# A change to a kernel

A Trainium2 kernel in raw Bass. Each change is traced through the code before it is run; then its result is given, and at the end why.

## The inputs

The reference program's inputs, by name, type and shape:

~~~text
x: float32 [16, 64, 256]
ctx_2048: float32 [16, 64, 256]
L0_xattn_wq: float32 [256, 256]
L0_xattn_bq: float32 [256]
L0_xattn_wkv: float32 [512, 256]
L0_xattn_bkv: float32 [512]
L0_xattn_wp: float32 [256, 256]
L0_xattn_bp: float32 [256]
L0_ffn_gate_weight: float32 [8, 256]
L0_ffn_gate_w: float32 [8, 176, 256]
L0_ffn_up_w: float32 [8, 176, 256]
L0_ffn_down_w: float32 [8, 256, 176]
L0_ffn_sh_gate_w: float32 [352, 256]
L0_ffn_sh_up_w: float32 [352, 256]
L0_ffn_sh_down_w: float32 [256, 352]
L1_xattn_Wq: float32 [256, 2048]
L1_xattn_Wk: float32 [256, 2048]
L1_xattn_Wv: float32 [256, 2048]
L1_xattn_Wo: float32 [2048, 256]
L1_ffn_W: float32 [256, 256]
L1_ffn_b: float32 [256]
L1_ffn_lora_A: float32 [8, 16, 256]
L1_ffn_lora_B: float32 [8, 256, 16]
L1_ffn_gate_w: float32 [8, 256]
L1_ffn_gate_b: float32 [8]
L2_xattn_Wh: float32 [2, 128, 128]
L2_xattn_wg_w: float32 [256, 256]
L2_xattn_wo_w: float32 [256, 256]
L2_xattn_gn_gamma: float32 [256]
L2_xattn_gn_beta: float32 [256]
L2_ffn_Wg: float32 [256, 8]
L2_ffn_W1: float32 [8, 256, 704]
L2_ffn_W3: float32 [8, 256, 704]
L2_ffn_W2: float32 [8, 704, 256]
L3_ffn_W_q: float32 [256, 128]
L3_ffn_keys: float32 [2, 64, 64]
L3_ffn_down_embed: float32 [512, 256]
L3_ffn_up_embed: float32 [512, 256]
L3_ffn_gate_w: float32 [256, 1024]
L3_ffn_up_w: float32 [256, 1024]
L3_ffn_down_w: float32 [1024, 256]
~~~

## The kernel

This version passes the check below. Parts that the changes do not touch are left out, as marked.

~~~python
import itertools
from contextlib import ExitStack, contextmanager
import concourse.bass as bass
import numpy as np
from concourse import mybir
F32 = mybir.dt.float32
I32 = mybir.dt.int32
U32 = mybir.dt.uint32
ALU = mybir.AluOpType
ACT = mybir.ActivationFunctionType
AX = mybir.AxisListType
P = 128
T = 1024
D = 256
KB = D // P
NT = T // P
SEQ = 64
SEQS = T // SEQ
LOADED = 16
# ... lines 20 to 23 left out
EXPERTS = 8
TILES = 2 * T // P + EXPERTS - 1
# ... lines 26 to 29 left out
class Chain:
    def __init__(self, eng, sem, passed):
        self.eng, self.sem, self.passed, self.base, self.n = eng, sem, passed, 0, 0
    def step(self, ins):
        ins.then_inc(self.sem, 1)
        self.n += 1
        self.eng.wait_ge(self.sem, self.base + self.n)
    def mark(self, ins):
        ins.then_inc(self.sem, 1)
        self.n += 1
    def wait(self):
        self.eng.wait_ge(self.sem, self.base + self.n)
# ... lines 42 to 53 left out
        self.base, self.n = start + trips * per, 0
class Core:
    def __init__(self, nc, ctx, dram):
        self.nc, self.ctx, self.dram = nc, ctx, dram
# ... lines 58 to 60 left out
    def sb(self, name, shape, dt=F32):
        return self.ctx.enter_context(self.nc.sbuf_tensor(name, shape, dt))
# ... lines 63 to 79 left out
    def take(self, *dims, dt=F32, rows=P):
        n = int(np.prod(dims))
        assert self.at + n <= self.width, (self.at, n, self.width)
        ap = self.buf[0:rows, self.at:self.at + n]
        self.at += n
        if dt != F32:
            ap = ap.bitcast(dt)
        if len(dims) > 1:
            names = "abcde"[:len(dims)]
            ap = ap.rearrange(f"p ({' '.join(names)}) -> p {' '.join(names)}",
                              **{c: d for c, d in zip(names[1:], dims[1:])})
        return ap
def bc(ap, axis, n):
    shape = list(ap.shape)
    return ap.unsqueeze(axis).broadcast_to(shape[:axis] + [n] + shape[axis:])
def shared(nc, ctx, dram):
    k = Core(nc, ctx, dram)
    k.X = k.sb("X", [P, NT, D])
    k.CTXT = k.sb("CTXT", [P, KB, T])
    k.XNT = k.sb("XNT", [P, KB, T])
    k.xs = [k.sb(f"xs{p}", [P, D]) for p in (0, 1)]
    k.xT = [k.sb(f"xT{p}", [P, KB, P]) for p in (0, 1)]
    k.st = [k.sb(f"st{p}", [P, 6]) for p in (0, 1)]
    k.mv = [k.sb(f"mv{p}", [P, 2]) for p in (0, 1)]
    k.ve = [k.sb(f"ve{p}", [P, 1]) for p in (0, 1)]
    k.rstd = [k.sb(f"rstd{p}", [P, 1]) for p in (0, 1)]
    k.ident = k.sb("ident", [P, P])
    k.ones = k.sb("ones", [P, P])
    k.tri = k.sb("tri", [P, P])
# ... lines 109 to 115 stand in the diff
    k.strip1 = k.sb("strip1", [P, 4])
    k.col8 = k.sb("col8", [P, 4, 32])
    k.strips = k.sb("strips", [P, 2, 4, 4])
    k.strip_ok = k.sem("strip_ok")
    k.bank = k.ctx.enter_context(nc.psum_tensor("bank", [P, 8, 512], F32))
    k.big = k.sb("big", [P, 38200])
    k.arena_buf, k.early, k.late = k.big[:, 0:16200], k.big[:, 16200:29400], k.big[:, 29400:38200]
    k.sh_g, k.sh_u, k.sh_d = k.sb("shared_g", [P, KB, 352]), k.sb("shared_u", [P, KB, 352]), k.sb("shared_d", [P, 3, D])
    k.gates = k.sb("gates", [P, 2, KB, EXPERTS])
    k.bias0 = k.sb("bias0", [P, D + 4])
    k.moe, k.moe_at = None, None
    k.x_tile = k.sem("x_tile")
# ... lines 128 to 139 left out
def constants(k):
    def pool(e):
        e.memset(k.ident[:, :], 0.0).then_inc(k.const, 1)
        e.memset(k.ones[:, :], 1.0).then_inc(k.const, 1)
        e.memset(k.tri[:, :], 1.0).then_inc(k.const, 1)
# ... lines 145 to 151 stand in the diff
        e.iota(k.slot_no[:, :], pattern=[[1, TILES]], base=0, channel_multiplier=0,
               allow_small_or_imprecise_dtypes=True).then_inc(k.const, 1)
        e.wait_ge(k.const, 9)
        e.affine_select(out=k.ident[:, :], in_=k.ident[:, :], compare_op=ALU.not_equal, fill=1.0,
                        base=0, pattern=[[-1, P]], channel_multiplier=1).then_inc(k.const, 1)
        e.affine_select(out=k.tri[:, :], in_=k.tri[:, :], compare_op=ALU.is_ge, fill=0.0,
                        base=-1, pattern=[[1, P]], channel_multiplier=-1).then_inc(k.const, 1)
        e.affine_select(out=k.lower[:, :, :], in_=k.lower[:, :, :], compare_op=ALU.is_ge, fill=0.0,
                        base=-1, pattern=[[1, EXPERTS], [-1, EXPERTS]], channel_multiplier=0)\
# ... lines 161 to 166 left out
        e.affine_select(out=k.strips[:, 0], in_=k.strips[:, 0], compare_op=ALU.is_ge, fill=0.0, base=0,
                        pattern=[[-32, 4], [-8, 4]], channel_multiplier=1)
        e.affine_select(out=k.strips[:, 1], in_=k.strips[:, 1], compare_op=ALU.not_equal, fill=1.0, base=0,
                        pattern=[[-32, 4], [-1, 4]], channel_multiplier=1)
        e.affine_select(out=k.col8[:, :, :], in_=k.col8[:, :, :], compare_op=ALU.is_ge, fill=0.0, base=0,
                        pattern=[[-8, 4], [1, 32]], channel_multiplier=0).then_inc(k.strip_ok, 1)
        e.wait_ge(k.strip_ok, 2)
        e.affine_select(out=k.strips[:, 0], in_=k.strips[:, 0], compare_op=ALU.is_ge, fill=0.0, base=7,
                        pattern=[[32, 4], [8, 4]], channel_multiplier=-1)
        e.affine_select(out=k.col8[:, :, :], in_=k.col8[:, :, :], compare_op=ALU.is_ge, fill=0.0, base=7,
                        pattern=[[8, 4], [-1, 32]], channel_multiplier=0).then_inc(k.strip_ok, 1)
# ... lines 178 to 189 left out
    return dict(pool=pool, pe=pe, act=act, dve=dve)
# ... lines 191 to 211 left out
def ln_tiles_dve(e, k, ch, at0, free=None, then=None):
# ... lines 213 to 238 left out
    ch.step(e.tensor_reduce(am, src, AX.X, ALU.max, apply_absolute_value=True))
# ... lines 240 to 249 left out
def attention_qdq(k, l):
    H, HD = 16, 16
    HP, RG, R = H // 2, 4, 32
    at0 = 8 * l
    done0 = LOADED + 8 * l
    A = Arena(k.arena_buf, 16200)
    W = Arena(k.early, 3472)
# ... lines 257 to 268 left out
    mx, ri = [A.take(H) for _ in (0, 1)], [A.take(H) for _ in (0, 1)]
# ... lines 270 to 273 left out
    S = {n: k.sem("a0_" + n) for n in per_tile + ("wq_ld", "wk_ld", "wp_ld", "w_dq", "w_ps", "w_sb", "hd", "p_sb",
                                                 "pt_ps", "pt_sb")}
# ... lines 276 to 281 left out
    def sp(e):
        e.dma_start(wn[0], g["wq"]).then_inc(S["wq_ld"], 16)
        e.dma_start(bqk, g["bqk"]).then_inc(S["wk_ld"], 16)
        e.dma_start(wk, g["wkT"]).then_inc(S["wk_ld"], 16)
        e.dma_start(k.CTXT[:, :, :], g["ctxT"]).then_inc(k.ctx_ld, 16)
        e.dma_start(wv, g["wvT"]).then_inc(S["wk_ld"], 16)
        for dst, src in ((wn[1], g["wp"]), (bv, g["bv"]),
                         (bp, g["bp"].partition_broadcast(P))):
            e.dma_start(dst, src).then_inc(S["wp_ld"], 16)
    def pool(e):
# ... lines 292 to 297 left out
        e.affine_select(out=head, in_=head, compare_op=ALU.is_ge, fill=0.0, base=0,
                        pattern=[[-HD, RG * 2]], channel_multiplier=1).then_inc(k.masks, 1)
        e.wait_ge(k.masks, masks0 + 4)
        e.affine_select(out=head, in_=head, compare_op=ALU.is_ge, fill=0.0, base=HD - 1,
                        pattern=[[HD, RG * 2]], channel_multiplier=-1).then_inc(k.masks, 1)
# ... lines 303 to 306 left out
        for p in (0, 1):
            e.affine_select(out=ones[p], in_=ones[p], compare_op=ALU.is_ge, fill=0.0, base=0,
                            pattern=[[0, H], [-SEQ, 2]], channel_multiplier=1).then_inc(k.masks, 1)
        e.wait_ge(k.masks, masks0 + 9)
        for p in (0, 1):
            e.affine_select(out=ones[p], in_=ones[p], compare_op=ALU.is_ge, fill=0.0, base=SEQ - 1,
                            pattern=[[0, H], [SEQ, 2]], channel_multiplier=-1).then_inc(k.masks, 1)
# ... lines 314 to 334 left out
    def dve(e):
        ch = k.chain(e, "dve")
# ... lines 337 to 343 left out
        def maxima(t):
# ... lines 345 to 349 left out
            e.tensor_tensor(pr[p], s, bc(m, 3, SEQ), ALU.subtract).then_inc(S["d_sb"], 1)
# ... lines 351 to 358 left out
        def result(t):
            e.wait_ge(S["y_ps"], t + 1)
            e.wait_ge(S["x_pre"], t + 1)
            e.tensor_tensor(k.X[:, t, :], k.X[:, t, :], k.bank[:, V, D:2 * D], ALU.add).then_inc(k.x_tile, 1)
# ... lines 363 to 371 left out
        e.tensor_tensor(bkm, bc(odd, 1, KB), bc(bqk[:, 2:4], 2, 2), ALU.mult).then_inc(S["hd"], 1)
        normalise(1)
        e.wait_ge(k.x_tile, done0)
# ... lines 375 to 456 left out
    def pe(e):
# ... lines 458 to 485 left out
        def values(t):
            if t >= 3:
                e.wait_ge(k.x_tile, done0 + t - 2)
# ... lines 489 to 534 left out
        def result(t):
# ... lines 536 to 539 left out
            mm(e, bank[:, V, D:2 * D], [(oT[t % 2][:, kb], wT[1][:, kb]) for kb in range(KB)]).then_inc(S["y_ps"], 1)
# ... lines 541 to 570 left out
    return dict(sp=sp, pool=pool, dve=dve, act=act, pe=pe)
def rank_dve(e, ch, k, mask, s, n, ra, rb):
# ... lines 573 to 575 left out
    ch.mark(e.tensor_tensor(a, bc(s, 2, n), bc(s, 3, n), ALU.is_gt))
    ch.step(e.tensor_tensor(b, bc(s, 2, n), bc(s, 3, n), ALU.is_equal))
    ch.step(e.tensor_tensor(b, b, bc(k.lower[:, 0:n, 0:n], 1, groups), ALU.mult))
    ch.step(e.tensor_tensor(a, a, b, ALU.add))
    ch.step(e.tensor_reduce(mask, a, AX.X, ALU.add))
    ch.step(e.tensor_scalar(mask, mask, 2.0, None, ALU.is_lt))
# ... lines 582 to 588 stand in the diff
    NB = -(-F // row)
    FP = NB * row
    RING, YS = 4, 2
    LAG = 1 if shared_expert else 0
    WGU, WD = KB * 2 * F, NB * D
    STRIDE = WGU + WD
# ... lines 595 to 601 stand in the diff
    A = Arena(k.big[:, low:3384], 3384 - low)
    hot = A.take(2, NT, P)
    slot = A.take(2, NT, TILES)
    LG, EX, W8, MK, PRE, CN = [A.take(NT, E) for _ in range(6)]
    DM = LG
    mxr, smr, rir, sumd = [A.take(NT) for _ in range(4)]
    pos, pt, pr = [A.take(2, NT) for _ in range(3)]
# ... lines 609 to 611 left out
    eidf = A.take(TILES)
    run, invT = [hot[:, 1, 3 + n].rearrange("p (t e) -> p t e", e=E) for n in range(4)], hot[:, 1, 7]
    ra, rb = hot[:, 0, 0:4].rearrange("p t m -> p (t m)"), hot[:, 0, 4:8].rearrange("p t m -> p (t m)")
    eq = hot[:, 1, 0:3].rearrange("p t m -> p (t m)")[:, 0:TILES * E].rearrange("p (s e) -> p s e", e=E)
    A = Arena(k.big[:, low:3384], 3384 - low)
    h1, hh, hT = A.take(F), A.take(FP), A.take(NB, P)
    xgT = [A.take(KB, P) for _ in (0, 1)]
    ys = [A.take(D) for _ in range(YS)]
    if shared_expert:
        A = Arena(k.big[:, 3384:16200], 16200 - 3384)
        XN = A.take(NT, D)
        ring = A.take(2 * RING, D)
        hT = [hT, A.take(NB, P)]
        FS, FB = 352, (128, 128, 96)
        sg, sh = [A.take(512) for _ in (0, 1)], A.take(2, len(FB), 512)
        shg, shu, shd = k.sh_g, k.sh_u, k.sh_d
    else:
# ... lines 629 to 645 stand in the diff
    k.moe_at = {n: start[n] + ends[n] for n in MOE_SEMS}
    TURN, LOGIT, COUNT, INV = 0, 2 + 2 * LAG, 2 + 2 * LAG, 3 + 2 * LAG
    if shared_expert:
        GU, HT, Y, XT = (4, 5), (6, 7), (0, 1), (2, 3)
# ... lines 650 to 652 left out
    def after(e, name, n):
        e.wait_ge(S[name], start[name] + n)
    def tell(ins, name, n=1):
        return ins.then_inc(S[name], n)
    def sp(e):
        if shared_expert:
            for dst, src in ((gw, g[prefix + "_gate"]), (shg[:, :, :], g["sh_g"]), (shu[:, :, :], g["sh_u"]),
                             (shd[:, 0:2], g["sh_d"][0:256].rearrange("(b p) d -> p b d", p=P)),
                             (shd[0:96, 2], g["sh_d"][256:352])):
                tell(e.dma_start(dst, src), "gate_ld", 16)
        else:
            tell(e.dma_start(gw, g[prefix + "_gate"]), "gate_ld", 16)
        order = [(x, 0) for x in range(E)] if shared_expert else \
            [(x, d) for d, group in ((2, (3, 4)), (3, (1, 2, 5)), (5, (0, 6, 7))) for x in group]
        for x, d in order:
            if d:
                e.wait_ge(k.x_tile, LOADED + 8 * min(d, l))
            w = WB[:, x * STRIDE:(x + 1) * STRIDE]
            tell(e.dma_start(w[:, 0:WGU], g[prefix + "_gu"][x].rearrange("p k f -> p (k f)")), "wts", 16)
            tell(e.dma_start(w[0:row, WGU:STRIDE].rearrange("p (b d) -> p b d", d=D),
# ... lines 673 to 679 stand in the diff
        if shared_expert:
            for n in range(6):
# ... lines 682 to 702 stand in the diff
            ln_stats_dve(e, k, ch, t, t)
        for n in range(4):
            ch.mark(e.memset(run[n][:, 0:NT], 0.0))
            ch.mark(e.memset(sums[n][:, 0:E], 0.0))
        for t in range(NT):
            p = t % 2
            e.wait_ge(k.ln_rstd, at0 + t + 1)
            e.tensor_scalar(XN[:, t], k.X[:, t, :], k.mv[p][:, 0:1], k.rstd[p][:, 0:1], ALU.subtract, ALU.mult)\
# ... lines 711 to 714 left out
        after(e, "lg_ps", NT)
        ch.step(e.tensor_reduce(mxr, lg, AX.X, ALU.max))
        tell(e.tensor_tensor(LG, lg, bc(mxr, 2, E), ALU.subtract), "mx")
        after(e, "ex", 1)
        ch.step(e.tensor_reduce(smr, EX, AX.X, ALU.add))
        ch.step(e.reciprocal(rir, smr))
        ch.step(e.tensor_tensor(EX, EX, bc(rir, 2, E), ALU.mult))
# ... lines 722 to 727 left out
        tell(e.tensor_tensor(W8, EX, MK, ALU.mult), "mk")
        after(e, "mk", 1)
        if not shared_expert:
            ch.step(e.tensor_reduce(smr, W8, AX.X, ALU.add))
            ch.step(e.reciprocal(rir, smr))
            ch.step(e.tensor_tensor(W8, W8, bc(rir, 2, E), ALU.mult))
        after(e, "cnt", 1)
        ch.mark(e.tensor_copy(PRE, k.bank[:, COUNT, 0:NT * E].rearrange("p (t e) -> p t e", e=E)))
# ... lines 736 to 741 left out
        for n, d in enumerate((1, 2, 4)):
            if n == 0:
                ch.mark(e.tensor_tensor(PRE, PRE, OFF, ALU.add))
            ch.step(e.tensor_tensor(sums[n + 1][:, E:2 * E], sums[n][:, E:2 * E], sums[n][:, E - d:2 * E - d], ALU.add))
        bend, before_it = sums[3][:, E:2 * E], sums[3][:, E - 1:2 * E - 1]
        ch.step(e.tensor_scalar(bx, before_it, float(P), 1.0, ALU.mult, ALU.add))
        ch.step(e.tensor_tensor(PRE, PRE, bc(bx, 1, NT), ALU.add))
        ch.step(e.tensor_tensor(DM, PRE, MK, ALU.mult))
# ... lines 750 to 761 stand in the diff
        tell(e.tensor_copy(invT[0:TILES], k.bank[0:TILES, INV, 0:P]), "inv_sb")
        after(e, "inv_t", 1)
        tell(e.tensor_copy(inv, k.bank[:, INV, P:P + TILES]), "inv")
        for d, w in ((pos[:, 0], wA), (pos[:, 1], wB)):
            ch.step(e.tensor_tensor(CN, DM, bc(d, 2, E), ALU.is_equal))
            ch.step(e.tensor_tensor(CN, CN, W8, ALU.mult))
            ch.step(e.tensor_reduce(w, CN, AX.X, ALU.add))
        ch.step(e.tensor_tensor(eq, bc(bend, 1, TILES), bc(k.slot_no[:, :], 2, E), ALU.is_le))
        ch.step(e.tensor_reduce(eidf, eq, AX.X, ALU.add))
        tell(e.tensor_scalar(eid, eidf, E - 1.0, float(STRIDE), ALU.min, ALU.mult), "eid")
# ... lines 772 to 774 left out
        if shared_expert:
            for t in range(NT):
                after(e, "shy_ps", t + 1)
                tell(e.tensor_tensor(k.X[:, t, :], k.X[:, t, :], k.bank[:, SHY[t % 2], 0:D], ALU.add), "shy")
        def product(s):
# ... lines 780 to 788 left out
            tell(ins, "h_sb")
        def turned(s):
            after(e, "ht_ps", s + 1)
            tell(e.tensor_copy(hT[s % 2][:, 4:NB], k.bank[:, HT[0] + 1, 0:(NB - 4) * P]
                               .rearrange("p (b m) -> p b m", m=P)), "ht_dve")
        def result(s):
            after(e, "y_ps", s + 1)
            if s >= YS:
                after(e, f"y_st{s % YS}", 16 * (s // YS))
            tell(e.tensor_copy(ys[s % YS], k.bank[:, Y[s % 2], 0:D]), "y_sb")
        for s in range(TILES):
            product(s)
            if s >= 1 + LAG:
                result(s - 1 - LAG)
            if NB > 4:
                turned(s)
# ... lines 805 to 814 stand in the diff
            e.wait_ge(k.xt_ps, at0 + t + 1 + CREDIT)
            dst = k.XNT[:, :, t * P:(t + 1) * P] if shared_expert else k.xT[t % 2][:, :, :]
            if not shared_expert and t >= 2:
                after(e, "lg_ps", t - 1)
            e.copy(dst, k.bank[:, TURN + t % 2, 0:D].rearrange("p (k m) -> p k m", k=KB)).then_inc(k.xt_sb, 1)
        def shared(n):
            after(e, "sh_ps", n + 1)
            if n >= 2:
                after(e, "sh_h", n - 1)
            m, b = FB[n % 3], SHB[n % 2]
            tell(e.activation(sg[n % 2][0:m], k.bank[0:m, b, :], ACT.Silu), "sh_s")
            tell(e.copy(sh[0:m, n // 3, n % 3], k.bank[0:m, b + 1, :]), "sh_u")
        after(e, "mx", 1)
        tell(e.activation(EX, LG, ACT.Exp), "ex")
        if shared_expert:
            for n in range(6):
                shared(n)
        def rows(s):
# ... lines 833 to 835 left out
            tell(e.copy(xgT[s % 2], k.bank[:, XT[s % 2], 0:D].rearrange("p (k m) -> p k m", k=KB)), "xgt_sb")
        def gate(s):
# ... lines 838 to 840 left out
            src = k.bank[:, GU[s % 2], 0:F] if shared_expert else k.bank[:, 0:NC, 0:chunk]
            dst = h1 if shared_expert else h1.rearrange("p (n c) -> p n c", n=NC)
            tell(e.activation(dst, src, ACT.Silu), "hs")
        def turned(s):
            after(e, "ht_ps", s + 1)
            if s >= 1 + LAG:
                after(e, "y_ps", s - LAG)
# ... lines 848 to 856 stand in the diff
            if s < TILES:
                gate(s)
            if s + 1 < TILES and not LAG:
                rows(s + 1)
            if s >= LAG:
# ... lines 862 to 871 stand in the diff
            if n >= 2 and b == 0:
                after(e, "sh_u", n - 1)
            w, c = (shg, shu)[b], n % 3
            ins = mm(e, bank[0:FB[c], SHB[n % 2] + b, :],
                     [(w[:, kb, c * P:c * P + FB[c]], k.XNT[:, kb, n // 3 * 512:(n // 3 + 1) * 512]) for kb in range(KB)])
            if b == 1:
                tell(ins, "sh_ps")
        def shared_down(t):
            if t == 0:
                after(e, "sh_h", 3)
            if t == 4:
                after(e, "sh_h", 6)
            if t >= 2:
                after(e, "shy", t - 1)
            tell(mm(e, bank[:, SHY[t % 2], 0:D],
                    [(sh[0:n, t // 4, b, t % 4 * P:(t % 4 + 1) * P], shd[0:n, b]) for b, n in enumerate(FB)]), "shy_ps")
# ... lines 888 to 964 left out
        def down(s):
            after(e, "ht_act", s + 1)
            if NB > 4:
                after(e, "ht_dve", s + 1)
            if s >= 1 + LAG:
                after(e, "y_sb", s - LAG)
            for b in range(NB):
                ins = e.matmul(bank[:, Y[s % 2], 0:D], hT[s % 2][0:row, b, :],
                               WB[0:row, bass.ds(at[s] + (WGU + b * D), D)], start=b == 0, stop=b == NB - 1)
            tell(ins, "y_ps")
        place(0)
        turn(0)
        for s in range(TILES + 1 + LAG):
            if s < TILES:
                gate_up(s)
            if LAG and 1 <= s <= TILES:
                turn_h(s - 1)
            if not LAG and s >= 1:
                down(s - 1)
            if s + 1 < TILES:
                turn(s + 1)
            if not LAG and s < TILES:
# ... lines 987 to 993 stand in the diff
    FIRST = 4
    at0, done0 = 8 * l, LOADED + 8 * l
    A = Arena(k.arena_buf, 16200)
    W, W2 = Arena(k.late, 2048), Arena(k.late[:, 6900:8800], 1900)
    w3 = [a.take(3, KB, HD) for a in (W, W, W2, W2)]
    wo = [W.take(D) for _ in (0, 1)]
    qT = [A.take(T) for _ in (0, 1)]
# ... lines 1001 to 1003 left out
    cT = A.take(T)
    mx, sm, ri = A.take(NT), A.take(NT), A.take(NT)
    assert A.at <= 8000
    A = Arena(k.big[:, 8000:16200], 8200)
    kT = [A.take(T) for _ in range(FIRST)]
    v = [A.take(NT, HD) for _ in range(FIRST)]
    S = {n: k.sem("a2_" + n) for n in
         ("w0", "w1", "w2", "w3", "o0", "o1", "f_ps", "f_sb", "s_ps", "d_sb", "p_sb", "pb", "qk_ps", "qk_sb", "v_ps", "v_sb", "pt_ps",
          "pt_act", "pt_dve", "wo_ps", "wo_sb", "c_ps", "c_sb")}
    wsem, osem = [S["w0"], S["w1"], S["w2"], S["w3"]], [S["o0"], S["o1"]]
    g = k.dram
    masks0 = k.count_masks(1)
# ... lines 1016 to 1041 stand in the diff
            ln_rstd_pool(e, k, at0 + t, t % 2)
    def dve(e):
        ch = k.chain(e, "dve")
        e.sem_inc(S["wo_sb"], 2)
# ... lines 1046 to 1052 left out
        def v_copy(h):
            if h < FIRST:
                return
            e.wait_ge(S["v_ps"], h - FIRST + 1)
            e.tensor_copy(v[h % FIRST], k.bank[:, VB:VB + 2, :].rearrange("p b (t d) -> p (b t) d", d=HD))\
                .then_inc(S["v_sb"], 1)
        def softmax(h):
# ... lines 1060 to 1062 left out
            e.tensor_tensor(s_sb, s, bc(mx, 2, SEQ), ALU.subtract).then_inc(S["d_sb"], 1)
# ... lines 1064 to 1067 left out
            e.tensor_tensor(pb[64:128, :, 1], s_sb[64:128], bc(ri[64:128], 2, SEQ), ALU.mult).then_inc(S["pb"], 1)
# ... lines 1069 to 1086 left out
        for j in range(4):
            e.wait_ge(S["wo_ps"], (H - 1) * 4 + (j + 1))
            for t in (2 * j, 2 * j + 1):
                e.tensor_tensor(k.X[:, t], k.X[:, t], k.bank[:, QK0 + j % 2, (t % 2) * D:(t % 2 + 1) * D],
                                ALU.add).then_inc(k.x_tile, 1)
    def act_first(e):
# ... lines 1093 to 1132 left out
    def pe_first(e):
        for h in range(FIRST):
            e.wait_ge(wsem[h], 16)
# ... lines 1136 to 1146 left out
    def pe(e):
# ... lines 1148 to 1151 left out
        e.wait_ge(S["f_sb"], 2 * FIRST)
        def project(h):
            e.wait_ge(wsem[h % FIRST], 16 * (h // FIRST + 1))
# ... lines 1155 to 1176 left out
        def out_proj(h, last=False):
            e.wait_ge(osem[h % 2], 16 * (h // 2 + 1))
            e.wait_ge(S["c_sb"], h + 1)
            for j in range(4):
                if last and j >= 2:
                    e.wait_ge(k.x_tile, done0 + 2 * (j - 1))
# ... lines 1183 to 1189 left out
        def pv(h):
            e.wait_ge(S["pt_act"], h + 1)
            e.wait_ge(S["pt_dve"], h + 1)
            for t in range(NT):
                ins = e.matmul(bank[:, CB + t // 4, (t % 4) * P:(t % 4 + 1) * P], v[h % FIRST][:, t], pT[:, t],
# ... lines 1195 to 1197 left out
        for h in range(H):
            scores(h)
            if h + 1 < H:
# ... lines 1201 to 1203 left out
                if h + 1 >= FIRST:
                    e.wait_ge(S["v_sb"], h + 2 - FIRST)
            turn_p(h)
            if h > 0:
                e.wait_ge(S["qk_sb"], qk_at(min(h + 2, H)) + 2)
# ... lines 1209 to 1215 stand in the diff
    def at(self, i, p, name):
        return i * (2 * len(self.names)) + (2 * self.names.index(name) + p + 1)
    def done(self, ins):
        ins.then_inc(self.sem, 1)
# ... lines 1220 to 1223 left out
def lora_mixture(k, l):
    E, R = EXPERTS, 16
    at0, done0 = 8 * l, LOADED + 8 * l
    A = Arena(k.big[:, 0:3500], 3500)
    W = Arena(k.late[:, 2100:4100], 2000)
    ga = W.take(KB, E + E * R)
# ... lines 1230 to 1239 left out
    S = {n: k.sem("l3_" + n) for n in ("ld", "xa_ps", "xa_sb", "shift", "exp", "xw", "at_ps", "at_sb", "y_ps", "x_pre")}
    g = k.dram
    TURN, XAB = 4, 6
    def sp(e):
        for dst, src in ((ga, g["l3_ga"]), (wt, g["l3_w"]), (lb, g["l3_b"]),
                         (bias, g["l3_bias"].partition_broadcast(P)), (gb, g["l3_gb"].partition_broadcast(P))):
            e.dma_start(dst, src).then_inc(S["ld"], 16)
# ... lines 1247 to 1255 left out
    def dve(e):
        ch = k.chain(e, "dve")
# ... lines 1258 to 1267 left out
        e.tensor_tensor(EX, LG, bc(top, 2, E), ALU.subtract).then_inc(S["shift"], 1)
# ... lines 1269 to 1274 left out
        for t in range(0, NT, 2):
            xa = XA[:, t:t + 2, E:E + E * R].rearrange("p t (e r) -> p t e r", r=R)
            e.tensor_tensor(xa, xa, bc(EX[:, t:t + 2], 3, R), ALU.mult).then_inc(S["xw"], 1)
        for t in range(NT):
            e.wait_ge(S["x_pre"], t + 1)
            e.wait_ge(S["y_ps"], t // 2 * 2 + 2)
            e.tensor_tensor(k.X[:, t, :], k.X[:, t, :], k.bank[:, t // 2, (t % 2) * D:(t % 2 + 1) * D], ALU.add)\
                .then_inc(k.x_tile, 1)
    def act(e):
# ... lines 1284 to 1299 left out
        for t in range(NT):
            e.wait_ge(S["at_ps"], t + 1)
            if t >= 2:
                e.wait_ge(S["y_ps"], t - 1)
            e.copy(xaT[t % 2], k.bank[:, TURN + t % 2, 0:P]).then_inc(S["at_sb"], 1)
    def pe(e):
# ... lines 1306 to 1331 left out
        def low_rank(t):
            e.wait_ge(S["at_sb"], t + 1)
            e.matmul(bank[:, t // 2, (t % 2) * D:(t % 2 + 1) * D], xaT[t % 2], lb, start=False, stop=True,
                     skip_group_check=True).then_inc(S["y_ps"], 1)
# ... lines 1336 to 1349 left out
    return dict(sp=sp, pool=pool, dve=dve, act=act, pe=pe)
def retention_buffers(k):
    W = Arena(k.late[:, 4100:6900], 2800)
    H, HD = 2, 128
# ... lines 1354 to 1359 left out
def retention(k, l):
    H, HD = 2, 128
    at0, done0 = 8 * l, LOADED + 8 * l
    r4 = k.ret
    wh, wg, wo, gam, bet, dn = [r4[n] for n in ("wh", "wg", "wo", "gam", "bet", "dn")]
# ... lines 1365 to 1373 left out
    S = {n: k.sem("r4_" + n) for n in ("q_ps", "q_sb", "wr", "wg", "s_ps", "abd", "o_ps", "var", "root", "yn", "yt_ps",
                                       "yt_sb", "y_ps")}
# ... lines 1376 to 1379 left out
    def sp(e):
        for dst, src in ((wh, g["r4_wh"]), (wg, g["r4_wg"]), (wo, g["r4_wo"]), (dn, g["r4_decay"]),
                         (gam, g["r4_gamma"].partition_broadcast(P)), (bet, g["r4_beta"].partition_broadcast(P))):
            e.dma_start(dst, src).then_inc(r4["ld"], 16)
# ... lines 1384 to 1399 left out
    def dve(e):
        ch = k.chain(e, "dve")
# ... lines 1402 to 1429 left out
        def add(t):
            e.wait_ge(S["y_ps"], t + 1)
            e.tensor_tensor(k.X[:, t, :], k.X[:, t, :], k.bank[:, Y + t % 2, 0:D], ALU.add).then_inc(k.x_tile, 1)
# ... lines 1433 to 1441 left out
    def act(e):
# ... lines 1443 to 1456 left out
        for t in range(NT):
            e.wait_ge(S["yt_ps"], t + 1)
            if t >= 2:
                e.wait_ge(S["y_ps"], t - 1)
            e.copy(yT[t % 2], k.bank[:, TURN + t % 2, 0:D].rearrange("p (k m) -> p k m", k=KB)).then_inc(S["yt_sb"], 1)
    def pe(e):
# ... lines 1463 to 1495 left out
        def project(t):
            e.wait_ge(S["yt_sb"], t + 1)
            if t >= 2:
                e.wait_ge(k.x_tile, done0 + t - 1)
            mm(e, bank[:, Y + t % 2, 0:D], [(yT[t % 2][:, kb], wo[:, kb]) for kb in range(KB)]).then_inc(S["y_ps"], 1)
# ... lines 1501 to 1522 left out
    return dict(sp=sp, pool=pool, dve=dve, act=act, pe=pe)
def decay_masks(heads, n):
    gam = np.float32(1.0) - np.float32(2.0) ** (np.float32(-5.0) - np.arange(heads, dtype=np.float32))
    idx = np.arange(n, dtype=np.float32)
# ... lines 1527 to 1530 left out
def feature_attention(k, l):
    G = 8
    J = 4
    R = 32
    RG = P // R
# ... lines 1536 to 1543 left out
    at0, done0 = 8 * l, LOADED + 8 * l
# ... lines 1545 to 1556 left out
    names = ("ld", "cm", "xm", "cv", "s_ps", "mx", "nt_ps", "nm", "t_ps", "ex", "v_ps", "vs", "o_ps", "od", "v_sb")
    S, start = k.again(names)
    def after(e, name, n):
        e.wait_ge(S[name], start[name] + n)
    def halves(u):
# ... lines 1562 to 1568 stand in the diff
    def pool(e):
        def keys(t):
            if t >= 2:
                after(e, "s_ps", STEPS * UNITS * (t - 1))
            e.tensor_tensor(cm[t % 2], bc(cr[:, t], 1, J), bc(k.strip8[:, :], 2, D), ALU.mult).then_inc(S["cm"], 1)
        def queries(t):
# ... lines 1575 to 1577 left out
            e.tensor_tensor(xm[t % 2], bc(k.xs[t % 2][:, :], 1, J), bc(k.strip8[:, :], 2, D), ALU.mult)\
# ... lines 1579 to 1609 left out
    def dve(e):
        ch = k.chain(e, "dve")
# ... lines 1612 to 1616 left out
        def top(u, r):
# ... lines 1618 to 1622 left out
            e.tensor_reduce(nm[t % 2][:, b, r * R + 2 * jp:r * R + 2 * jp + 2],
                            k.bank[:, SBK + step % SBN, :].rearrange("p (j n) -> p j n", j=2), AX.X, ALU.max,
                            negate=True).then_inc(S["mx"], 1)
# ... lines 1626 to 1629 left out
        def final(t):
            after(e, "v_sb", t + 1)
            e.tensor_tensor(k.X[:, t, :], k.X[:, t, :], tmp, ALU.add).then_inc(k.x_tile, 1)
# ... lines 1633 to 1655 left out
    def act(e):
# ... lines 1657 to 1662 left out
        def exps(u):
            for n, pair in enumerate((B_, A_)):
# ... lines 1665 to 1668 left out
                e.activation(pt[u % 2][:, r].rearrange("p r j n -> p r (j n)"), k.bank[:, r, :], ACT.Exp,
                             scale=float(G) ** -0.5).then_inc(S["ex"], 1)
# ... lines 1671 to 1692 left out
    def pe(e):
# ... lines 1694 to 1780 left out
            if u % UNITS == 1 and t > 0:
                sort(t - 1)
            if u > 0:
                values(u - 1, 1)
# ... lines 1785 to 1791 stand in the diff
    RD, HALF = 64, T // 2
    IB, EB, UB = I // P, NE // P, 4
    MINE, SETS = 4, (0, 2, 6)
    at0, done0 = 8 * l, LOADED + 8 * l
    A, A2 = Arena(k.arena_buf, 16200), Arena(k.late, 8800)
    W = Arena(k.early, 13200)
# ... lines 1798 to 1802 left out
    qT = A.take(T)
# ... lines 1804 to 1808 left out
    iota, eight = W.take(NE), W.take(TOP)
    m0, m1, m8, ex = [W.take(NT, TOP) for _ in range(4)]
# ... lines 1811 to 1819 left out
    S = {n: k.sem("p7_" + n) for n in names}
# ... lines 1821 to 1825 left out
    def sp(e):
        e.wait_ge(k.x_tile, LOADED + 8 * min(l, 6))
        for dst, src in ((wq, g["p7_q"]), (keys, g["p7_keys"]), (wgu, g["p7_gu"]), (de, g["p7_de"]),
                         (ue, g["p7_ue"]), (dn, g["p7_dn"])):
            e.dma_start(dst, src).then_inc(S["ld"], 16)
        e.wait_ge(k.x_tile, LOADED + 8 * l)
        e.dma_start(g["xd"].rearrange("(t p) d -> p t d", p=P), k.X[:, :, :]).then_inc(S["xd"], 16)
        e.wait_ge(S["xd"], 16)
        e.dma_start(XP.rearrange("p (j h) d -> p j h d", h=2), g["xd"].rearrange("(j p h) d -> p j h d", p=P, h=2))\
            .then_inc(S["xp"], 16)
        for u in range(NT):
            e.wait_ge(k.x_tile, done0 + u + 1)
            e.dma_start(rows(u // 2, u % 2), XP[:, u]).then_inc(S["st"], 16)
        e.wait_ge(S["st"], 16 * NT)
# ... lines 1840 to 1853 left out
    def dve(e):
        ch = k.chain(e, "dve")
# ... lines 1856 to 1874 left out
        def both(b):
# ... lines 1876 to 1882 left out
            e.tensor_tensor(ex[:, r], m8[:, r], bc(m8[:, r, 0], 2, TOP), ALU.subtract).then_inc(S["top"], 1)
# ... lines 1884 to 1886 left out
        def places(b):
# ... lines 1888 to 1902 left out
            e.tensor_tensor(w8[:, r], ex[:, r], bc(ri[:, r], 2, TOP), ALU.mult).then_inc(S["ix"], 1)
# ... lines 1904 to 1922 left out
        def add(u):
# ... lines 1924 to 1926 left out
            e.tensor_tensor(XP[:, u], XP[:, u], k.bank[:, OUT + u % 2, 0:D], ALU.add).then_inc(k.x_tile, 1)
# ... lines 1928 to 1976 left out
    def act(e):
# ... lines 1978 to 1990 left out
        def exp(b):
            r = slice(UB * b, UB * b + UB)
            e.wait_ge(S["top"], b + 1)
            e.activation(ex[:, r], ex[:, r], ACT.Exp).then_inc(S["exp"], 1)
        def hot(n, pair):
            for m in range(n, n + pair):
# ... lines 1997 to 2003 left out
                e.activation(away[m % 2], iota, ACT.Abs, bias=nix[:, u, c:c + 1]).then_inc(S["near"], 1)
# ... lines 2005 to 2049 left out
    def pe(e):
# ... lines 2051 to 2088 left out
        def down(u):
            if u == 0:
                e.wait_ge(S["e_sb"], 2 * EB)
            if u >= 2:
                e.wait_ge(k.x_tile, done0 + u - 1)
# ... lines 2094 to 2138 left out
    return dict(sp=sp, pool=pool, dve=dve, act=act, pe=pe, stores=True)
# ... lines 2140 to 2149 left out
def later_layers(a, rows, cols):
# ... lines 2151 to 2175 left out
    gu = np.stack([a["L3_ffn_gate_w"].reshape(D, 2, 512), a["L3_ffn_up_w"].reshape(D, 2, 512)], axis=2)
    g["p7_gu"] = gu.reshape(KB, P, 4, 512).transpose(1, 0, 2, 3)
    g["p7_de"], g["p7_ue"], g["p7_dn"] = rows(a["L3_ffn_down_embed"].T), rows(a["L3_ffn_up_embed"]), rows(a["L3_ffn_down_w"])
# ... lines 2179 to 2181 left out
    ind = np.tile(np.eye(4, dtype=np.float32), (8, 1)).reshape(8, 4, 4)
    ind = np.concatenate([ind[0:1], np.zeros((7, 4, 4), np.float32)]).reshape(32, 4)
    ind = np.repeat(np.tile(ind, (4, 1))[:, :, None], P, axis=2)
    g["f6_tables"] = np.concatenate([sel.reshape(4, P, P).transpose(1, 0, 2), ind], axis=1)
# ... lines 2186 to 2193 stand in the diff
        out_st = k.sem("out_st")
        block = ctx.enter_context(nc.Block())
        def run(e, who):
# ... lines 2197 to 2202 stand in the diff
                    s[who](e)
        @block.sync
        def _(e):
            xr = dram["x"].rearrange("(t p) d -> p t d", p=P)
            e.dma_start(k.X[:, 0:2, :], xr[:, 0:2]).then_inc(k.x_first, 16)
            e.dma_start(k.X[:, 2:NT, :], xr[:, 2:NT]).then_inc(k.x_tile, 16)
            run(e, "sp")
            if "stores" in stages[-1]:
                return
            e.wait_ge(k.x_tile, LOADED + 8 * (len(stages) - 1))
# ... lines 2213 to 2243 left out
def kernel(**inputs):
# ... lines 2245 to 2248 left out
    arrays, dram = {}, {}
    for name, v in laid_out(a).items():
        arrays[name] = np.ascontiguousarray(v)
        dram[name] = nc.dram_tensor(name, v.shape, mybir.dt.from_np(v.dtype), kind="ExternalInput").ap()
# ... lines 2253 to 2256 left out
~~~

## The check

Each version is built for the chip and then run in the instruction-level simulator with its race detector on. The run must end, and the outputs must be finite and agree with the reference within bounds. A version can fail by a data race, a semaphore race, a deadlock, NaN or inf, wrong values, a read of memory that it has not written, or a refusal by the build. The simulator fills memory that was never written with NaN and refuses most reads of bytes that still belong to an earlier tile. The race detector takes semaphore waits and drains, with what follows from them, as order. Queue order serves between TensorE's matmuls and transposes, except in the row-tile case below; on another engine it does not order a compute instruction's write after an earlier compute instruction's read, whatever the distance. It also counts as data races, when nothing orders them, two engines on one PSUM bank and 32-partition quadrant, reads included; two matmuls from different row tiles of one tiling mode into one bank and quadrant; and two Pool instructions in which different Q7 cores both read or both write the same 16 partitions, the cores being counted from each operand's start partition. A wait on an engine's compute instruction covers its earlier compute instructions. Most reads of SBUF or PSUM bytes last written under another tensor's name are refused, padding included.

## Change 1, to the kernel above

~~~diff
--- before.py
+++ after.py
@@ -109,7 +109,7 @@
     k.lower = k.sb("lower", [P, EXPERTS, EXPERTS])
     k.slot_no = k.sb("slot_no", [P, TILES])
     k.row_no = k.sb("row_no", [P, P])
-    k.token_no = k.sb("token_no", [P, NT])
+    k.token_no = k.sb("token_no", [P, 2, NT])
     k.zeros = k.sb("zeros", [P, P])
     k.half = k.sb("half", [P, 1])
     k.strip8 = k.sb("strip8", [P, 4])
@@ -145,7 +145,7 @@
         e.memset(k.lower[:, :, :], 1.0).then_inc(k.const, 1)
         e.iota(k.row_no[:, :], pattern=[[1, P]], base=1, channel_multiplier=0,
                allow_small_or_imprecise_dtypes=True).then_inc(k.const, 1)
-        e.iota(k.token_no[:, :], pattern=[[P, NT]], base=0, channel_multiplier=1,
+        e.iota(k.token_no[:, :, :], pattern=[[T, 2], [P, NT]], base=T, channel_multiplier=1,
                allow_small_or_imprecise_dtypes=True).then_inc(k.const, 1)
         e.memset(k.half[:, :], -0.5).then_inc(k.const, 1)
         e.memset(k.zeros[:, :], 0.0).then_inc(k.const, 1)
@@ -582,7 +582,7 @@
 RANK_STEPS = 6
 MOE_SEMS = ("gate_ld", "wts", "xn_st", "lg_ps", "mx", "ex", "mk", "cnt", "hot", "inv_ps", "inv_sb", "inv_t", "inv", "eid",
             "xg0", "xg1", "xg2", "xg3", "xgt_ps", "xgt_sb", "gu_ps", "hs", "h_sb", "ht_ps", "ht_act", "ht_dve",
-            "y_ps", "y_sb", "y_st0", "y_st1", "ga0", "ga1", "sh_ps", "sh_s", "sh_u", "sh_h", "shy_ps", "shy")
+            "y_ps", "y_sb", "y_st0", "y_st1", "ga0", "ga1", "ga2", "ga3", "sh_ps", "sh_s", "sh_u", "sh_h", "shy_ps", "shy")
 def experts(k, l, F, chunk, row, base, shared_expert, prefix):
     E = EXPERTS
     NC = F // chunk
@@ -595,7 +595,7 @@
     at0, done0 = 8 * l, LOADED + 8 * l
     WB = k.big[:, base:base + E * STRIDE]
     U = Arena(k.big[:, 0:3384], 3384)
-    idx, inv = U.take(2, NT, dt=I32), U.take(TILES, dt=I32)
+    inv = U.take(TILES, dt=I32)
     eid = U.take(TILES, dt=I32)
     wA, wB = U.take(NT), U.take(NT)
     low = U.at
@@ -629,17 +629,19 @@
         XN = k.XNT.ap().rearrange("p k t -> p (k t)").rearrange("p (u d) -> p u d", d=D)
         ring = XN
         hT = [hT, hT]
-    xg, ya = ring[:, 0:RING], ring[:, RING:2 * RING]
+    xg, ya = ring[:, 0:RING], ring.rearrange("p (n q) d -> p n q d", q=2)
     gw = k.gates[:, shared_expert * 1]
     g = k.dram
     xn_d, yg_d = g["xn"], g["yg"]
+    to_xn = xn_d.rearrange("(c t p) d -> t p c d", p=P, t=NT)
+    from_yg = yg_d.rearrange("(c t p) d -> t p c d", p=P, t=NT)
     if k.moe_at is None:
         S = {n: k.sem("m_" + n) for n in MOE_SEMS}
         k.moe, k.moe_at = S, {n: 0 for n in MOE_SEMS}
     S, start = k.moe, dict(k.moe_at)
-    ends = dict(gate_ld=16 * (1 + 4 * shared_expert), wts=16 * 2 * E, xn_st=16 * NT, lg_ps=NT, mx=1, ex=1, mk=1, cnt=1,
+    ends = dict(gate_ld=16 * (1 + 4 * shared_expert), wts=16 * 2 * E, xn_st=16 * (NT + 1), lg_ps=NT, mx=1, ex=1, mk=1, cnt=1,
                 hot=2, inv_ps=1, inv_sb=1, inv_t=1, inv=1, eid=1, xgt_ps=TILES, xgt_sb=TILES, gu_ps=TILES, hs=TILES, h_sb=TILES,
-                ht_ps=TILES, ht_act=TILES, ht_dve=TILES * (NB > 4), y_ps=TILES, y_sb=TILES, ga0=16 * NT, ga1=16 * NT,
+                ht_ps=TILES, ht_act=TILES, ht_dve=TILES * (NB > 4), y_ps=TILES, y_sb=TILES, ga0=32, ga1=32, ga2=32, ga3=32,
                 sh_ps=6, sh_s=6, sh_u=6, sh_h=6, shy_ps=NT, shy=NT)
     ends.update({f"xg{q}": 16 * len(range(q, TILES, RING)) for q in range(RING)})
     ends.update({f"y_st{q}": 16 * len(range(q, TILES, YS)) for q in range(YS)})
@@ -673,7 +675,16 @@
                              g[prefix + "_d"][x].rearrange("(b p) d -> p b d", p=row)), "wts", 16)
         for t in range(NT):
             e.wait_ge(k.ln_out, at0 + t + 1)
-            tell(e.dma_start(xn_d[t * P:(t + 1) * P, :], XN[:, t]), "xn_st", 16)
+            tell(e.dma_start(to_xn[t][:, 1:3], bc(XN[:, t], 1, 2)), "xn_st", 16)
+            if t == 0:
+                tell(e.dma_start(to_xn[0][:, 0], XN[:, 0]), "xn_st", 16)
+    def sp_last(e):
+        for q in range(YS):
+            after(e, f"y_st{q}", ends[f"y_st{q}"])
+        for t in range(NT):
+            if t >= 4:
+                e.wait_ge(k.x_tile, done0 + t - 3)
+            tell(e.dma_start(ya[:, t % 4], from_yg[t][:, 1:3]), f"ga{t % 4}", 16)
     def pool(e):
         for t in range(NT):
             ln_rstd_pool(e, k, at0 + t, t % 2)
@@ -682,21 +693,23 @@
                 after(e, "sh_u", n + 1)
                 both = sh[0:FB[n % 3], n // 3, n % 3]
                 tell(e.tensor_tensor(both, both, sg[n % 2][0:FB[n % 3]], ALU.mult), "sh_h")
-        after(e, "inv", 1)
-        after(e, "xn_st", 16 * NT)
-        for s in range(TILES):
+        def fetch(s):
             if s >= RING:
                 after(e, "xgt_ps", s - RING + 1)
             tell(e.indirect_dma_start(xg[:, s % RING], None, xn_d, bass.IndirectOffsetOnAxis(ap=inv[:, s:s + 1], axis=0)),
                  f"xg{s % RING}", 16)
-        for q in range(YS):
-            after(e, f"y_st{q}", ends[f"y_st{q}"])
-        for t in range(NT):
-            if t >= 2:
-                e.wait_ge(k.x_tile, done0 + t - 1)
-            for q in (0, 1):
-                tell(e.indirect_dma_start(ya[:, 2 * (t % 2) + q], None, yg_d,
-                                          bass.IndirectOffsetOnAxis(ap=idx[:, q, t:t + 1], axis=0)), f"ga{t % 2}", 16)
+        def deliver(s):
+            after(e, "y_sb", s + 1)
+            tell(e.indirect_dma_start(yg_d, bass.IndirectOffsetOnAxis(ap=inv[:, s:s + 1], axis=0), ys[s % YS], None),
+                 f"y_st{s % YS}", 16)
+        after(e, "inv", 1)
+        after(e, "xn_st", 16 * (NT + 1))
+        for s in range(RING):
+            fetch(s)
+        for s in range(TILES):
+            if s + RING < TILES:
+                fetch(s + RING)
+            deliver(s)
     def dve(e):
         ch = k.chain(e, "dve")
         for t in (0, 1):
@@ -750,12 +763,11 @@
         ch.mark(e.tensor_reduce(pos[:, 0], DM, AX.X, ALU.max))
         ch.step(e.tensor_reduce(sumd, DM, AX.X, ALU.add))
         ch.step(e.tensor_tensor(pos[:, 1], sumd, pos[:, 0], ALU.subtract))
-        ch.mark(e.tensor_scalar(idx, pos, -1.0, None, ALU.add))
         ch.step(e.tensor_scalar(pt, pos, 1.0 / P, -0.5 - 0.5 / P, ALU.mult, ALU.add))
         ch.step(e.tensor_scalar(pt, pt, ROUND, ROUND, ALU.add, ALU.subtract))
         ch.mark(e.scalar_tensor_tensor(pr, pt, -float(P), pos, ALU.mult, ALU.add))
         ch.step(e.tensor_tensor(slot, bc(pt, 3, TILES), bc(bc(k.slot_no[:, :], 1, NT), 1, 2), ALU.is_equal))
-        ch.step(e.tensor_tensor(slot, slot, bc(bc(k.token_no[:, :], 2, TILES), 1, 2), ALU.mult))
+        ch.step(e.tensor_tensor(slot, slot, bc(k.token_no[:, :, :], 3, TILES), ALU.mult))
         for q in (0, 1):
             tell(e.tensor_tensor(hot[:, q], bc(pr[:, q], 2, P), bc(k.row_no[:, :], 1, NT), ALU.is_equal), "hot")
         after(e, "inv_ps", 1)
@@ -805,10 +817,9 @@
         for s in range(TILES - 1 - LAG, TILES):
             result(s)
         for t in range(NT):
-            p = t % 2
-            after(e, f"ga{p}", 32 * (t // 2 + 1))
-            ch.step(e.scalar_tensor_tensor(k.X[:, t], ya[:, 2 * p], wA[:, t:t + 1], k.X[:, t], ALU.mult, ALU.add))
-            e.scalar_tensor_tensor(k.X[:, t], ya[:, 2 * p + 1], wB[:, t:t + 1], k.X[:, t], ALU.mult, ALU.add)\
+            after(e, f"ga{t % 4}", 16 * (t // 4 + 1))
+            ch.step(e.scalar_tensor_tensor(k.X[:, t], ya[:, t % 4, 0], wA[:, t:t + 1], k.X[:, t], ALU.mult, ALU.add))
+            e.scalar_tensor_tensor(k.X[:, t], ya[:, t % 4, 1], wB[:, t:t + 1], k.X[:, t], ALU.mult, ALU.add)\
                 .then_inc(k.x_tile, 1)
     def act(e):
         for t in range(NT):
@@ -848,9 +859,6 @@
             n = min(NB, 4)
             tell(e.copy(hT[s % 2][0:row, 0:n], k.bank[0:row, HT[s % 2], 0:n * P].rearrange("p (b m) -> p b m", m=P)),
                  "ht_act")
-        def store(s):
-            after(e, "y_sb", s + 1)
-            tell(e.dma_start(yg_d[s * P:(s + 1) * P, :], ys[s % YS]), f"y_st{s % YS}", 16)
         after(e, "eid", 1)
         rows(0)
         for s in range(TILES + LAG):
@@ -862,10 +870,6 @@
                 turned(s - LAG)
             if s + 1 < TILES and LAG:
                 rows(s + 1)
-            if s >= 1 + LAG:
-                store(s - 1 - LAG)
-        for s in range(TILES - 1, TILES):
-            store(s)
     def pe(e):
         bank = k.bank
         def share(n, b):
@@ -987,7 +991,7 @@
                 turn_h(s)
             if LAG and s >= 2:
                 down(s - 2)
-    return dict(sp=sp, pool=pool, dve=dve, act=act, pe=pe)
+    return dict(sp=sp, sp_last=sp_last, pool=pool, dve=dve, act=act, pe=pe)
 def attention_wide(k, l):
     H, HD = 16, 128
     HALF = T // 2
@@ -1016,26 +1020,27 @@
     QK0, VB, TB, CB, SB_ = 0, 2, 2, 4, 6
     def qk_at(h):
         return 4 * h - 2 * min(h, FIRST)
+    def load(e, h):
+        e.dma_start(w3[h % FIRST], g["a2_qkv"][h:h + 1].rearrange("h p c k f -> p (h c) k f"))\
+            .then_inc(wsem[h % FIRST], 16)
+    def load_o(e, h):
+        e.dma_start(wo[h % 2], g["a2_o"][h:h + 1].rearrange("h p d -> p (h d)")).then_inc(osem[h % 2], 16)
+    def sp_first(e):
+        for h in range(FIRST):
+            load(e, h)
+        load_o(e, 0)
+        load_o(e, 1)
     def sp(e):
-        def load(h):
-            e.dma_start(w3[h % FIRST], g["a2_qkv"][h:h + 1].rearrange("h p c k f -> p (h c) k f"))\
-                .then_inc(wsem[h % FIRST], 16)
-        def load_o(h):
-            e.dma_start(wo[h % 2], g["a2_o"][h:h + 1].rearrange("h p d -> p (h d)")).then_inc(osem[h % 2], 16)
-        for h in range(FIRST):
-            load(h)
-        load_o(0)
-        load_o(1)
         for h in range(H):
             if h + FIRST < H:
                 if h < FIRST:
                     e.wait_ge(S["qk_ps"], qk_at(h + 1))
                 else:
                     e.wait_ge(S["v_ps"], h - FIRST + 1)
-                load(h + FIRST)
+                load(e, h + FIRST)
             if 1 <= h < H - 1:
                 e.wait_ge(S["wo_ps"], 4 * h)
-                load_o(h + 1)
+                load_o(e, h + 1)
     def pool(e):
         e.memset(pb, 0.0).then_inc(k.masks, 1)
         for t in range(NT):
@@ -1209,7 +1214,7 @@
                 out_proj(h - 1)
             pv(h)
         out_proj(H - 1, last=True)
-    return dict(sp=sp, pool=pool, dve=dve, act=act, pe=pe, pe_first=pe_first, act_first=act_first)
+    return dict(sp=sp, sp_first=sp_first, pool=pool, dve=dve, act=act, pe=pe, pe_first=pe_first, act_first=act_first)
 class Stages:
     def __init__(self, sem, *names):
         self.sem, self.names = sem, names
@@ -1562,7 +1567,7 @@
         return u // UNITS, u % UNITS // 2, u % 2
     def strips(pair):
         return (0, 1) if pair == A_ else (2, 3)
-    def sp(e):
+    def sp_first(e):
         e.wait_ge(k.moe["y_ps"], k.moe_at["y_ps"] - TILES + NT)
         e.dma_start(cr, k.dram["ctx"].rearrange("(t p) d -> p t d", p=P)).then_inc(S["ld"], 16)
         e.dma_start(tables, k.dram["f6_tables"]).then_inc(S["ld"], 16)
@@ -1785,7 +1790,7 @@
         values(NU - 1, 0)
         values(NU - 1, 1)
         sort(NT - 1)
-    return dict(sp=sp, pool=pool, dve=dve, act=act, pe=pe)
+    return dict(sp_first=sp_first, pool=pool, dve=dve, act=act, pe=pe)
 def peer_mlp(k, l):
     I = 1024
     K, TOP, NE = PEER_KEYS, PEER_TOP, PEER_EXPERTS
@@ -2186,8 +2191,8 @@
     return g
 def program(nc, dram, out, which=range(LAYERS)):
     with ExitStack() as ctx:
-        dram = dict(dram, xn=nc.dram_tensor("xn", (T, D), F32, kind="Internal").ap(),
-                    yg=nc.dram_tensor("yg", (TILES * P, D), F32, kind="Internal").ap(),
+        dram = dict(dram, xn=nc.dram_tensor("xn", (3 * T, D), F32, kind="Internal").ap(),
+                    yg=nc.dram_tensor("yg", (3 * T, D), F32, kind="Internal").ap(),
                     xd=nc.dram_tensor("xd", (T, D), F32, kind="Internal").ap(), out=out)
         k = shared(nc, ctx, dram)
         stages = [constants(k)] + [MAKERS[l](k, n) for n, l in enumerate(which)]
@@ -2197,6 +2202,8 @@
             for n, s in enumerate(stages):
                 if who + "_first" in s:
                     s[who + "_first"](e)
+                if n > 0 and who + "_last" in stages[n - 1]:
+                    stages[n - 1][who + "_last"](e)
                 if n > 1 and who != "sp":
                     e.wait_ge(k.x_tile, LOADED + 8 * (n - 1))
                 if who in s:
~~~

### Trace

1. Hunks in order.
 - `token_no` grows to [P, 2, NT]; its iota gains an outer pattern `[T, 2]` and `base=T`.
 - `MOE_SEMS` gains ga2 and ga3. `idx` goes, so `inv` moves to offset 0 of the `U` arena.
 - `ya` now covers all 8 ring slots as 4 pairs. `to_xn` and `from_yg` are views of 3T-row DRAM tensors. `xn_st` ends at 16*(NT+1); ga0 to ga3 end at 32.
 - `sp` stores each XN tile twice, plus tile 0 once more. A new `sp_last` loads `ya`.
 - `pool` interleaves gathers (`fetch`) with scatters into `yg` (`deliver`); the second gather phase goes.
 - `dve` drops `idx`, multiplies `slot` by the new `token_no`, and reads `ya[:, t % 4, q]`.
 - `act` loses `store`.
 - `attention_wide` and `feature_attention` get `sp_first`; `run` calls `sp_last` of stage n-1 after `sp_first` of stage n. `xn` and `yg` become (3T, D).

2. Index values. The iota gives T + qT + 128t + p: for q=0, 1024 to 2047; for q=1, 2048 to 3071. The iota still adds one increment to `k.const`, so `wait_ge(k.const, 9)` keeps its count. `bc(k.token_no[:, :, :], 3, TILES)` has shape [P, 2, NT, TILES], equal to `slot`. An occupied slot row gets one token number; a row without a token sums to 0. These integers are exact in fp32. The matmuls that build `inv` are left out, so their order rests on the kept `inv_ps` and `inv_t` waits.

3. Are the gathered rows of `xn` all written? `to_xn[t][:, 1:3]` is rows 1024+128t+p and 2048+128t+p, and `bc(XN[:, t], 1, 2)` has shape [P, 2, D] with a zero source step. The Trainium skill's DMA page lets a source repeat. The extra store at t=0 writes rows 0 to 127, so index 0 is written. Nine DMAs give 144, and `after(e, "xn_st", 16 * (NT + 1))` waits for all. Rows 128 to 1023 stay unwritten, but no index names them. Closed.

4. Ring overlap: `ya[:, 0]` is slots 0 and 1, which are also `xg` slots. May `sp_last` overwrite a row still to be turned? It waits for y_st0 = 192 and y_st1 = 176 (12 and 11 scatters of 23 tiles). The last scatter follows y_sb 23, which follows y_ps 23, and PE turned every tile before its last `down`. For the non-shared layer the ring is XNT, whose `xn_st` stores pool had already awaited. Closed by the y_st waits.

5. `ya` reuse: t=4 writes pair 0 after `done0 + 1`, which is the add of t=0, its last reader. t=7 waits done0+4, the add of t=3. DVE waits ga0 at 16 for t=0 and 32 for t=4; only one load per ga semaphore is in flight. `from_yg[t][:, 1:3]` reads the two choice rows, and every token has both, so rows 1024 to 3071 are all written by scatters. Closed.

6. Deadlock? Pool issues fetch 0 to 3, then fetch(4) after xgt_ps 1, then deliver(0) after y_sb 1. fetch(5) follows deliver(0). PE needs tile 5 at `turn(5)` in loop trip s=4. In the non-shared case down(3) precedes it; with LAG, down(1) has been issued by trip 3. y_sb 1 is therefore reachable without tile 5. At the end, fetch(22) comes at s=18, before deliver(18). DVE's `result(2)` waits y_st0 at 16, posted by deliver(0). No cycle. `sp_first` of `feature_attention` waits on y_ps, which needs no SP work beyond weights and xn; `sp_last` comes next. `sp_first` of the wide attention has no wait. Closed.

7. `ys` and `inv` lifetimes. deliver(s) reads `ys[s % 2]`, and the copy for s+2 waits that scatter's y_st. `inv` lies below `low`, outside both reuse arenas. The next layer's work past the `x_tile` barrier follows the final adds, the ga loads and so all y_st. Closed.

8. Act lost its y_sb waits. `act_first` of the wide attention writes kT and v from column 8000 up; by its name f_ps would come from PE, after all downs, but those lines are left out. The ring ends at 3384 + 2048 + 2048 = 7480, below 8000. Above it lie hT[1], sg and sh: PE awaits the sh_h of pool before `shared_down`, and it reads hT itself. The printed lines show no new hazard.

9. DRAM writes of the scatters. Before, tile s was stored to rows 128s to 128s+127, disjoint between tiles. Now `indirect_dma_start(yg_d, ... inv[:, s:s + 1] ...)` sends every padding row to row 0 of `yg`. Are deliver(s) and deliver(s+1) ordered? deliver(s+1) waits y_sb s+2; `result(s+1)` waits `after(e, f"y_st{s % YS}", 16 * (s // YS))` in its own index. With s+1=21: y_st1 at 160, ten scatters, tiles 1 to 19. Tile 20 is not included. The fetches in between wait only on xgt_ps. So scatters 20 and 21 can be in flight together, as can 21 and 22.

10. Could queue order close it? Both are issued from Pool, and the skill's DMA page says two DMAs through the same queue are not ordered; the queue is no substitute for a wait on the completion semaphore. No such wait stands between adjacent scatters.

11. Do adjacent tiles share row 0? There are 23*128 = 2944 slots and 2048 assignments, so 896 slots are padding. Each of the eight experts rounds up to whole tiles. A typical count uses about 20 tiles, so tiles 20, 21 and 22 are wholly padding and each writes row 0 from all 128 partitions. Taking the whole of `yg` as each scatter's target would also give an overlap. Either way it is a write after write that nothing orders.

12. Does it harm values? Row 0 is never loaded: `from_yg[t][:, 1:3]` starts at row 1024. Duplicates within one scatter leave one writer's data there, harmless too. The numbers would come out right, so only the race detector stands against this version, through its rule on DRAM accesses.

13. Weighing: indices, waits, ring reuse and stage order hold. The fault met first is the unordered pair of scatters onto row 0 of `yg`, present on every schedule with two adjacent tiles that hold padding. The remaining doubt is how the detector records an indirect destination. The forecast is a data race in DRAM.

Verdict before the run: it fails with a data race (chance of passing: 42 in 100).

### Result

The version failed with a data race.

~~~text
RaceCondition: Single-core race (core 0)
WRITE(yg) without proper synchronization with prior op WRITE(yg) that updates m_y_st1 to 160, but this WRITE only waited on m_y_st1 >= 144. Both are SDMA packets (numbered per (queue, engine) ring, over the whole run, in the order their producers registered them): prior is packets on SWDGE queue 0 (qPoolDynamic) engines 13,14,15 (#42 on engine 0); current is packets on SWDGE queue 0 (qPoolDynamic) engines 0,1,2,3,4,5,6,7,8,9,10,11,12,13,14,15 (#43 on engine 0): the two DMAs spray these bytes over their engines differently (or the simulator does not know which engine moves which byte of one of  [cut]
Prior Instruction I-577 :  PL DMACopy out=[dt.float32@yg_set:[[256, 3072], [1, 256]]] in=[dt.float32@big_set+1438:[[38200, 128], [1, 256]], dt.int32@big_set+19:[[38200, 128], [1, 1]], R[Pool_last_index_575]] queue=qPoolDynamic mode=Copy oob_is_err=True cce_op=AluOpType.bypass single_packet=False ant_dge_precooked=False  update:S[m_y_st1]+=16
Current Instruction I-581 :  PL DMACopy out=[dt.float32@yg_set:[[256, 3072], [1, 256]]] in=[dt.float32@big_set+1182:[[38200, 128], [1, 256]], dt.int32@big_set+20:[[38200, 128], [1, 1]], R[Pool_last_index_579]] queue=qPoolDynamic mode=Copy oob_is_err=True cce_op=AluOpType.bypass single_packet=False ant_dge_precooked=False  update:S[m_y_st0]+=16
~~~

## Trying a fix

Steps 9 to 11 found it. The prior scatter reads `inv` column 19 and brings `m_y_st1` to 160; the current one, column 20, has waited only for 144. The message is cut after the engine lists. `deliver(s)` must wait for scatter s-1.

~~~diff
--- before.py
+++ after.py
@@ -700,4 +700,6 @@
                  f"xg{s % RING}", 16)
         def deliver(s):
+            if s >= 1:
+                after(e, f"y_st{(s - 1) % YS}", 16 * ((s - 1) // YS + 1))
             after(e, "y_sb", s + 1)
             tell(e.indirect_dma_start(yg_d, bass.IndirectOffsetOnAxis(ap=inv[:, s:s + 1], axis=0), ys[s % YS], None),
~~~

Scatter 20 now waits for `y_st1` at 160, and each later scatter for its predecessor's full count, so all writes to row 0 of `yg` form one chain. The wait concerns a DMA already issued from Pool, so it closes no cycle, and no increment is added. The remaining risk is a second fault behind the first: the `ya` loads, the second expert layer, or left-out code that relied on the activation engine's former `y_sb` waits. Chance of passing: 83 in 100.

The patched version passed the check.

The run confirms the added wait and step 6's finding of no deadlock; the patched version was not run on a chip. The patch cures the fault: the padding tiles are not known when the kernel is built, so `deliver` waits each time. It gives up the overlap of adjacent scatters, also where they share no row, and puts the `fetch` that follows behind the same wait. The other place to mend is the padding's destination: tiles could be given different unread rows of `yg`.

## Why change 1 failed

The deciding rule is on the Trainium skill's DMA page: within one queue of one engine a write is not ordered after an earlier write, and nothing is ordered across engines, so the queue is no substitute for a wait on the full completion count. Before the change, `yg_d[s * P:(s + 1) * P, :]` gave each tile its own rows.

On a chip the race is real, but the loads, `from_yg[t][:, 1:3]`, start at row 1024, so by the code the results would not suffer (not run).

The trace in hindsight. Steps 9 to 11 decided it. The reported pair is tiles 19 and 20; the trace named 20 with 21 and 21 with 22, which have the same gap by the code but are not reported. The 896 padding slots recount correctly.

Step 11 left open whether the checker takes all of `yg` as the target. That no earlier pair was reported, and that the prior is listed on only three engines, suggests real rows. "About 20 tiles" was an estimate that the pair fits. Row 0 as the padding index rests partly on left-out `inv` lines.

To carry over: when contiguous per-tile DMA stores become indirect scatters, check where padding rows land: if two scatters that can be in flight together share a row, the later one must come after the earlier one's completion, for example by a wait on the earlier one's full completion count or an explicit drain of Pool. A wait tied to buffer reuse two tiles back does not cover adjacent scatters.
